# A change to a kernel

A Trainium2 kernel in raw Bass. Each change is traced through the code before it is run; then its result is given, and at the end why.

## The inputs

From the reference program:

~~~python
kernel_name = 'mk_xattn_seq_d4_seqx_r4_2c7375'
~~~

The reference program's inputs, by name, type and shape:

~~~text
x: float32 [4, 1024, 256]
ctx_1024: float32 [4, 64, 256]
L0_xattn_W_qkv: float32 [768, 256]
L0_xattn_b_qkv: float32 [768]
L0_xattn_W_o: float32 [256, 256]
L0_xattn_b_o: float32 [256]
L0_xattn_ln_gamma: float32 [256]
L0_xattn_ln_beta: float32 [256]
L1_xattn_sa_ln_g: float32 [256]
L1_xattn_sa_ln_b: float32 [256]
L1_xattn_sa_in_w: float32 [768, 256]
L1_xattn_sa_in_b: float32 [768]
L1_xattn_sa_out_w: float32 [256, 256]
L1_xattn_sa_out_b: float32 [256]
L1_xattn_ca_q_ln_g: float32 [256]
L1_xattn_ca_q_ln_b: float32 [256]
L1_xattn_ca_kv_ln_g: float32 [256]
L1_xattn_ca_kv_ln_b: float32 [256]
L1_xattn_ca_in_w: float32 [768, 256]
L1_xattn_ca_in_b: float32 [768]
L1_xattn_ca_out_w: float32 [256, 256]
L1_xattn_ca_out_b: float32 [256]
L1_xattn_moe_ln_g: float32 [256]
L1_xattn_moe_ln_b: float32 [256]
L1_xattn_router_w: float32 [8, 256]
L1_xattn_router_b: float32 [8]
L1_xattn_e_fc1_w: float32 [8, 1024, 256]
L1_xattn_e_fc1_b: float32 [8, 1024]
L1_xattn_e_fc2_w: float32 [8, 256, 1024]
L1_xattn_e_fc2_b: float32 [8, 256]
L2_xattn_enc_in_w: float32 [768, 256]
L2_xattn_enc_in_b: float32 [768]
L2_xattn_enc_out_w: float32 [256, 256]
L2_xattn_enc_out_b: float32 [256]
L2_xattn_enc_ff1_w: float32 [1024, 256]
L2_xattn_enc_ff1_b: float32 [1024]
L2_xattn_enc_ff2_w: float32 [256, 1024]
L2_xattn_enc_ff2_b: float32 [256]
L2_xattn_enc_n1_s: float32 [256]
L2_xattn_enc_n1_b: float32 [256]
L2_xattn_enc_n2_s: float32 [256]
L2_xattn_enc_n2_b: float32 [256]
L2_xattn_enc_rel: float32 [256, 16]
L2_xattn_dec_sa_in_w: float32 [768, 256]
L2_xattn_dec_sa_in_b: float32 [768]
L2_xattn_dec_sa_out_w: float32 [256, 256]
L2_xattn_dec_sa_out_b: float32 [256]
L2_xattn_dec_ca_in_w: float32 [768, 256]
L2_xattn_dec_ca_in_b: float32 [768]
L2_xattn_dec_ca_out_w: float32 [256, 256]
L2_xattn_dec_ca_out_b: float32 [256]
L2_xattn_dec_ff1_w: float32 [1024, 256]
L2_xattn_dec_ff1_b: float32 [1024]
L2_xattn_dec_ff2_w: float32 [256, 1024]
L2_xattn_dec_ff2_b: float32 [256]
L2_xattn_dec_n1_s: float32 [256]
L2_xattn_dec_n1_b: float32 [256]
L2_xattn_dec_n2_s: float32 [256]
L2_xattn_dec_n2_b: float32 [256]
L2_xattn_dec_n3_s: float32 [256]
L2_xattn_dec_n3_b: float32 [256]
L2_xattn_dec_rel_self: float32 [256, 16]
L2_xattn_dec_rel_cross: float32 [256, 16]
L3_xattn_ln1_g: float32 [256]
L3_xattn_ln1_b: float32 [256]
L3_xattn_sa_wq: float32 [256, 256]
L3_xattn_sa_bq: float32 [256]
L3_xattn_sa_wk: float32 [256, 256]
L3_xattn_sa_bk: float32 [256]
L3_xattn_sa_wv: float32 [256, 256]
L3_xattn_sa_bv: float32 [256]
L3_xattn_sa_wo: float32 [256, 256]
L3_xattn_sa_bo: float32 [256]
L3_xattn_ln2_g: float32 [256]
L3_xattn_ln2_b: float32 [256]
L3_xattn_ca_wq: float32 [256, 256]
L3_xattn_ca_bq: float32 [256]
L3_xattn_ca_wk: float32 [256, 256]
L3_xattn_ca_bk: float32 [256]
L3_xattn_ca_wv: float32 [256, 256]
L3_xattn_ca_bv: float32 [256]
L3_xattn_ca_wo: float32 [256, 256]
L3_xattn_ca_bo: float32 [256]
L3_xattn_ln3_g: float32 [256]
L3_xattn_ln3_b: float32 [256]
L3_xattn_fc1_w: float32 [256, 1024]
L3_xattn_fc1_b: float32 [1024]
L3_xattn_fc2_w: float32 [1024, 256]
L3_xattn_fc2_b: float32 [256]
~~~

## The kernel

This version passes the check below. Parts that the changes do not touch are left out, as marked.

~~~python
from contextlib import ExitStack
import numpy as np
import concourse.bass as bass
from concourse import mybir
F32 = mybir.dt.float32
BF16 = mybir.dt.bfloat16
F16 = mybir.dt.float16
U32 = mybir.dt.uint32
ALU = mybir.AluOpType
ACT = mybir.ActivationFunctionType
AX = mybir.AxisListType
P = 128
D = 256
KT = D // P
H = 16
DK = D // H
HT = P // DK
B = 4
SQ = 1024
SC = 64
NT = B * SQ // P
TB = SQ // P
# ... lines 23 to 25 left out
CH = 512
SCALE = DK ** -0.5
PIECES = 6
KS = PIECES * DK
Q_PART = (0, 0, 0, 1, 1, 2)
K_PART = (0, 1, 2, 0, 1, 0)
VW = 3 * DK + 1
# ... lines 33 to 37 left out
        self.sem, self.base, self.total = sem, 0, 0
    def at(self, n):
        return self.base + n
# ... lines 41 to 53 left out
class Phase:
# ... lines 55 to 63 left out
    def sb(self, name, shape, dt=F32):
        return self.ctx.enter_context(self.nc.sbuf_tensor(f"{self.name}_{name}", shape, dt))
    def ps(self, name, shape, dt=F32):
        return self.ctx.enter_context(self.nc.psum_tensor(f"{self.name}_{name}", shape, dt))
    def sig(self, name, total):
        return self.signals(name, total)
def load_all(eng, pairs, loaded):
    for dst, src in pairs:
        eng.dma_start(dst, src).then_inc(loaded.sem, 16)
# ... lines 73 to 75 left out
def vector_statistics(eng, x, rows, tiles, raw, moments, stats_done, moments_step):
# ... lines 77 to 82 left out
    eng.tensor_tensor(spread, mean_e, mean_o, ALU.subtract).then_inc(moments_step.sem, 1)
# ... lines 84 to 103 left out
def transpose_phase(nc, signals, name, x, hT, consts, rows, tiles, cols=None, eps=1e-5):
    ident = consts["ident"]
    with Phase(nc, signals, name) as ph:
# ... lines 107 to 117 left out
        with nc.Block() as block:
# ... lines 119 to 123 left out
            def _(eng):
# ... lines 125 to 127 left out
                def body(t):
                    for u in range(2):
                        eng.wait_ge(stored.sem, stored.at(t + (u + 1)))
                        if norm:
                            eng.tensor_scalar(nrm[u][0:rows, :], x[0:rows, t + u, :],
                                              moments[0:rows, 0, bass.ds(t + u, 1)], rstd[0:rows, bass.ds(t + u, 1)],
                                              ALU.subtract, ALU.mult).then_inc(ready.sem, 1)
                        else:
                            eng.tensor_copy(nrm[u][0:rows, :], x[0:rows, t + u, :]).then_inc(ready.sem, 1)
                pairs(eng, tiles, body)
            @block.tensor
            def _(eng):
                def body(t):
                    for u in range(2):
                        eng.wait_ge(ready.sem, ready.at(t + (u + 1)))
                        eng.wait_ge(stored.sem, stored.at(t + (u + 1)))
                        for k in range(KT):
                            mm = eng.transpose(psT[u][:, k, 0:rows], nrm[u][0:rows, k * P:(k + 1) * P],
                                               ident[0:rows, 0:rows])
                        mm.then_inc(turned.sem, 1)
                pairs(eng, tiles, body)
            @block.scalar
            def _(eng):
                eng.sem_inc(stored.sem, 2)
                def body(t):
                    for u in range(2):
                        eng.wait_ge(turned.sem, turned.at(t + (u + 1)))
                        for k in range(KT):
                            dst = hT[:, k, bass.ds((t + u) * rows, rows)]
                            if norm:
                                act = eng.activation(dst, psT[u][:, k, 0:rows], ACT.Identity,
                                                     bias=cols[1][:, k:k + 1], scale=cols[0][:, k:k + 1])
                            else:
                                act = eng.activation(dst, psT[u][:, k, 0:rows], ACT.Copy)
                        act.then_inc(stored.sem, 1)
                pairs(eng, tiles, body)
def output_norm_phase(nc, signals, name, x, consts, gain_row, shift_row, eps):
    with Phase(nc, signals, name) as ph:
# ... lines 166 to 174 left out
        with nc.Block() as block:
            @block.sync
            def _(eng):
                eng.dma_start(gain[:], gain_row.partition_broadcast(P)).then_inc(loaded.sem, 16)
                eng.dma_start(shift[:], shift_row.partition_broadcast(P)).then_inc(loaded.sem, 16)
# ... lines 180 to 187 left out
            def _(eng):
                vector_statistics(eng, x, P, NT, raw, moments, stats_done, moments_step)
                eng.wait_ge(rstd_done.sem, rstd_done.at(2))
                with eng.Fori(0, NT) as t:
                    eng.tensor_scalar(x[:, t, :], x[:, t, :], moments[:, 0, bass.ds(t, 1)], rstd[:, bass.ds(t, 1)],
                                      ALU.subtract, ALU.mult).then_inc(ready.sem, 1)
# ... lines 194 to 197 left out
def context_heads_phase(nc, signals, name, sT, w_k, w_v, b_k, b_v, consts, Kbd, Vbd, rope=None):
    n_k = KT * (2 if rope else 1)
    with Phase(nc, signals, name) as ph:
# ... lines 201 to 211 left out
        cleared = ph.sig("cleared", 1)
# ... lines 213 to 216 left out
        with nc.Block() as block:
# ... lines 218 to 225 left out
            def _(eng):
                src = sT[:, :, :].rearrange("p k (b c) -> p (k b) c", c=SC)
# ... lines 228 to 247 left out
            def _(eng):
# ... lines 249 to 254 left out
                eng.wait_ge(cleared.sem, cleared.at(1))
                for b in range(B):
                    for s in range(2):
                        rows = slice(s * SC, (s + 1) * SC)
                        src = psV[b][rows, :].rearrange("p (j s d) -> p j s d", s=2, d=DK)[:, :, s, :]
                        eng.activation(Vbd[rows, b, :, s * (DK + 1):s * (DK + 1) + DK], src, ACT.Copy)
            @block.vector
            def _(eng):
# ... lines 263 to 265 left out
                eng.memset(Vbd[SC:P, :, :, PW - 1:PW], 1.0).then_inc(cleared.sem, 1)
# ... lines 267 to 280 left out
                else:
                    eng.sem_inc(turned.sem, 1)
# ... lines 283 to 290 left out
def cross_attention_phase(nc, signals, name, hT, x, rows, tiles, w_q, b_q, w_o, b_o, Kbd, Vbd, consts,
# ... lines 292 to 296 left out
    with Phase(nc, signals, name) as ph:
# ... lines 298 to 313 left out
        psO = ph.ps("psO", [P, 512])
# ... lines 315 to 327 left out
        p_ready = ph.sig("probs_ready", n)
# ... lines 329 to 349 left out
        with nc.Block() as block:
# ... lines 351 to 359 left out
            def _(eng):
                def transpose_probs(b, s, half):
                    u, tile = (s - 1) % 2, b * tiles + (s - 1)
                    if s >= 2 or half:
                        eng.wait_ge(p_turned.sem, p_turned.at(tile * 2 + half))
# ... lines 365 to 371 left out
                def batch(b):
                    for s in range(tiles + 4):
# ... lines 374 to 394 left out
                        if 1 <= s <= tiles:
                            eng.wait_ge(p_ready.sem, p_ready.at(b * tiles + s))
                            transpose_probs(b, s, 0)
                        if 2 <= s <= tiles + 1:
# ... lines 399 to 402 left out
                            for j in range(H // 2):
                                mm = eng.matmul(psO[0:rows, j * PW:(j + 1) * PW], pT[u][:, j, 0:rows],
# ... lines 405 to 431 left out
            def _(eng):
                def turn_probs(b, s, half):
                    u, tile = (s - 1) % 2, b * tiles + (s - 1)
                    eng.wait_ge(p_psum.sem, p_psum.at(tile * 2 + half + 1))
                    eng.activation(pT[u][:, half * 4:half * 4 + 4, 0:rows], psT[:, :, 0:rows], ACT.Copy)\
# ... lines 437 to 441 left out
                def batch(b):
                    for s in range(tiles + 4):
# ... lines 444 to 454 left out
                        if s < tiles:
                            u, tile = s % 2, b * tiles + s
                            eng.wait_ge(s_less.sem, s_less.at(tile + 1))
                            eng.activation(sc[u][0:rows], sc[u][0:rows], ACT.Exp).then_inc(p_ready.sem, 1)
                        if 3 <= s <= tiles + 2:
# ... lines 460 to 463 left out
                            eng.activation(cT[u][:, :, 0:rows],
                                           psC[:, :, 0:rows],
                                           ACT.Copy).then_inc(ct_ready.sem, 1)
# ... lines 467 to 470 left out
            def _(eng):
                eng.wait_ge(loaded.sem, loaded.at(n_load))
                def batch(b):
                    for s in range(tiles + 4):
# ... lines 475 to 489 left out
                        if s < tiles:
# ... lines 491 to 494 left out
                            src = psS
                            if bias:
# ... lines 497 to 501 left out
                                src = sc[u]
                            eng.tensor_reduce(top[u][0:rows], src[0:rows], AX.X, ALU.max).then_inc(s_top.sem, 1)
                            eng.wait_ge(s_top.sem, s_top.at(tile + 1))
                            eng.tensor_tensor(sc[u][0:rows], src[0:rows],
                                              top[u][0:rows].unsqueeze(2).to_broadcast([rows, H, SC]),
                                              ALU.subtract).then_inc(s_less.sem, 1)
                        if 2 <= s <= tiles + 1:
                            u, tile = s % 2, b * tiles + (s - 2)
                            got = psO[0:rows, 0:H * (DK + 1)].rearrange("p (h d) -> p h d", d=DK + 1)
# ... lines 511 to 525 left out
def self_heads_phase(nc, signals, name, hT, w_q, w_k, w_v, b_q, b_k, b_v, consts, Qd, Kd, Vd, rope=None):
    n_r = 2 if rope else 1
    ITEMS = []
    for half in range(2):
        ITEMS += [("qk", half, t, kind) for t in range(KT) for kind in range(2)]
        ITEMS += [("v", half, j, 0) for j in range(4)]
    n_qk, n_v = 8, 8
    index, seen = [], {"qk": 0, "v": 0}
    for item in ITEMS:
        index.append(seen[item[0]])
        seen[item[0]] += 1
    with Phase(nc, signals, name) as ph:
# ... lines 538 to 540 left out
        Vst = ph.sb("Vst", [P, B * H, TB, VW + 1], BF16)
        bq_scaled = ph.sb("bq_scaled", [P, KT])
        hS = [ph.sb(f"hS{u}", [P, KT, CH]) for u in range(2)]
        y = [ph.sb(f"y{u}", [P, CH]) for u in range(2)]
        y2 = [ph.sb(f"y2{u}", [P, CH]) for u in range(2)] if rope else None
        rest = [ph.sb(f"rest{u}", [P, CH]) for u in range(2)]
        piece = [ph.sb(f"piece{u}", [P, 3, CH], BF16) for u in range(2)]
        vrest = [ph.sb(f"vrest{u}", [P, H, DK]) for u in range(2)]
        psQ = [[ph.ps(f"psQ{u}{r}", [P, CH]) for r in range(n_r)] for u in range(2)]
# ... lines 550 to 572 left out
        def vst(b, j, part):
            return Vst[:, bass.ds(b * H, H), j, part * DK:(part + 1) * DK]
        with nc.Block() as block:
            @block.sync
            def _(eng):
                for dst, src in ((w[0], w_q), (w[1], w_k)):
                    for r in range(n_r):
                        eng.dma_start(dst[r][:], src[r]).then_inc(loaded.sem, 16)
                eng.dma_start(wv[:], w_v).then_inc(loaded.sem, 16)
                eng.dma_start(bv[:], b_v).then_inc(loaded.sem, 16)
                with eng.Fori(0, B) as b:
                    for half in range(2):
                        eng.dma_start(hS[half][:], hT[:, :, bass.ds(b * SQ + half * CH, CH)])\
                           .then_inc(staged[half].sem, 16)
                    for n, (what, half, t, kind) in enumerate(ITEMS):
                        if what == "qk":
                            g = b * n_qk + index[n]
# ... lines 590 to 592 left out
                            if index[n] == n_qk - 1:
                                eng.wait_ge(v_low.sem, v_low.at(b * n_v + n_v))
                            dst = (Kd if kind else Qd)[:, bass.ds(b * D + t * P, P), half * CH:(half + 1) * CH]
                            eng.dma_start(dst.rearrange("r p c -> p r c"), piece[index[n] % 2][:])\
                               .then_inc(written[index[n] % 2].sem, 16)
# ... lines 598 to 604 left out
            def _(eng):
                eng.wait_ge(loaded.sem, loaded.at(n_load))
                with eng.Fori(0, B) as b:
                    for n, (what, half, t, kind) in enumerate(ITEMS):
                        i = index[n]
                        if n % 8 == 0:
                            eng.wait_ge(staged[half].sem, staged[half].at(b * 16 + 16))
                        if what == "qk":
                            if i >= 2:
                                eng.wait_ge(qk_read.sem, qk_read.at(b * n_qk + (i - 1)))
                            for r in range(n_r):
                                for k in range(KT):
                                    mm = eng.matmul(psQ[i % 2][r][:], w[kind][r][:, k, t * P:(t + 1) * P],
                                                    hS[half][:, k, :], start=(k == 0), stop=(k == KT - 1))
                            mm.then_inc(qk_psum.sem, 1)
                        else:
# ... lines 621 to 623 left out
                            for k in range(KT):
                                mm = eng.matmul(psV[i % 2][:, 0:D], hS[half][:, k, t * P:(t + 1) * P], wv[:, k, :],
# ... lines 626 to 629 left out
            def _(eng):
# ... lines 631 to 633 left out
                with eng.Fori(0, B) as b:
                    for n in range(len(ITEMS) + 1):
                        if n < len(ITEMS):
                            what, half, t, kind = ITEMS[n]
                            i = index[n]
# ... lines 639 to 645 left out
                            if what == "v":
                                eng.wait_ge(v_psum.sem, v_psum.at(b * n_v + (i + 1)))
                                src = psV[i % 2][:, 0:D].rearrange("p (h d) -> p h d", d=DK)
                                eng.activation(vst(b, i, 0), src, ACT.Copy).then_inc(v_high.sem, 1)
                        if n >= 1:
                            what, half, t, kind = ITEMS[n - 1]
                            i = index[n - 1]
                            if what == "qk":
# ... lines 654 to 656 left out
                                eng.activation(piece[i % 2][:, 1, :], rest[i % 2][:], ACT.Copy).then_inc(mid.sem, 1)
                            else:
                                eng.wait_ge(v_rest.sem, v_rest.at(b * n_v + (i + 1)))
                                eng.activation(vst(b, i, 1), vrest[i % 2][:], ACT.Copy).then_inc(v_mid.sem, 1)
                    batch_over(eng, b)
            @block.vector
            def _(eng):
                with eng.Fori(0, B) as b:
                    for n, (what, half, t, kind) in enumerate(ITEMS):
                        i = index[n]
                        u = i % 2
                        if what == "qk":
                            g = b * n_qk + i
                            if rope:
                                cos, sin = rope[kind]
                                bias = b_k if kind else b_q
                                cs = slice(half * CH, (half + 1) * CH)
# ... lines 674 to 688 left out
                            eng.tensor_tensor(rest[u][:], y[u][:], piece[u][:, 0, :], ALU.subtract)\
                               .then_inc(rested.sem, 1)
                        else:
# ... lines 692 to 694 left out
                            eng.tensor_tensor(vrest[u][:], psV[u][:, 0:D].rearrange("p (h d) -> p h d", d=DK),
                                              vst(b, i, 0), ALU.subtract).then_inc(v_rest.sem, 1)
                    batch_over(eng, b)
            @block.gpsimd
            def _(eng):
                eng.memset(Vst[:, :, :, 3 * DK:VW + 1], 1.0)
                with eng.Fori(0, B) as b:
                    for n in range(len(ITEMS) + 1):
                        if n < len(ITEMS) and ITEMS[n][0] == "qk" and rope:
                            i = index[n]
                            eng.wait_ge(qk_read.sem, qk_read.at(b * n_qk + (i + 1)))
                            eng.tensor_tensor(y[i % 2][:], y[i % 2][:], y2[i % 2][:], ALU.add).then_inc(y_ready.sem, 1)
                        if n >= 1:
                            i = index[n - 1]
                            u = i % 2
                            if ITEMS[n - 1][0] == "qk":
# ... lines 711 to 713 left out
                                eng.tensor_tensor(piece[u][:, 2, :], rest[u][:], piece[u][:, 1, :], ALU.subtract)\
                                   .then_inc(low.sem, 1)
                            else:
                                eng.wait_ge(v_mid.sem, v_mid.at(b * n_v + (i + 1)))
                                eng.tensor_tensor(vst(b, i, 2), vrest[u][:], vst(b, i, 1), ALU.subtract)\
                                   .then_inc(v_low.sem, 1)
                    batch_over(eng, b)
def near_blocks_phase(nc, signals, name, q_rel, k_rel, far, mask_q, mask_k, q_near, k_near):
    HN = 17
    with Phase(nc, signals, name) as ph:
# ... lines 724 to 729 left out
        with nc.Block() as block:
# ... lines 731 to 739 left out
            def _(eng):
                done = 0
                far_b = far_sb[:].unsqueeze(2).to_broadcast([P, HN, 2 * P])
                mask_b = mask[:].unsqueeze(1).to_broadcast([P, HN, 2 * P])
                for side in range(2):
                    eng.wait_ge(loaded.sem, loaded.at(48 if side == 0 else 80))
                    eng.tensor_tensor(rel[:], rel[:], far_b, ALU.subtract).then_inc(step.sem, 1)
                    eng.wait_ge(step.sem, step.at(done + 1))
                    eng.tensor_tensor(rel[:], rel[:], mask_b, ALU.add).then_inc(step.sem, 1)
                    eng.wait_ge(step.sem, step.at(done + 2))
                    eng.tensor_copy((k_near[0] if side else q_near)[:], rel[:]).then_inc(step.sem, 1)
                    eng.wait_ge(step.sem, step.at(done + 3))
                    done += 3
                for piece in range(2):
                    src = rel if piece == 0 else rest
                    eng.tensor_tensor(rest[:], src[:], k_near[piece][:], ALU.subtract).then_inc(step.sem, 1)
                    eng.wait_ge(step.sem, step.at(done + 1))
                    eng.tensor_copy(k_near[piece + 1][:], rest[:]).then_inc(step.sem, 1)
                    eng.wait_ge(step.sem, step.at(done + 2))
                    done += 2
def self_attention_phase(nc, signals, name, Qd, Kd, Vd, cx, consts, causal, near=None):
    KB = SQ // P
    LOAD_AHEAD = 2
    RING = 4
    def max_units(qt):
        end = (qt + 1) * P if causal else SQ
        return [("A", qt, hf, min(CH, end - hf * CH)) for hf in range(2) if end > hf * CH]
    units = [m for qt in range(KB) for m in max_units(qt)]
    per_step = -(-(len(units) + 2) // 6)
# ... lines 769 to 781 stand in the diff
    nA = len(units)
    def q_from(kt):
        return kt * P if causal else 0
    def banks(lo, hi):
        return [(max(lo, c * CH), min(hi, (c + 1) * CH)) for c in range(2) if min(hi, (c + 1) * CH) > max(lo, c * CH)]
    with Phase(nc, signals, name) as ph:
        Qs = [ph.sb(f"Qs{r}", [KS + 1, SQ], BF16) for r in range(RING)]
        Ks = [ph.sb(f"Ks{r}", [KS + 1, SQ], BF16) for r in range(RING)]
        Pf = [ph.sb(f"Pf{r}", [P, SQ]) for r in range(4)]
        Pl = [ph.sb(f"Pl{r}", [P, SQ], F16) for r in range(4)]
        Vs = [ph.sb(f"Vs{r}", [P, TB, VW + 1], BF16) for r in range(RING)]
        oT = ph.sb("oT", [VW, SQ])
        mxp = ph.sb("mxp", [P, KB, 2])
        mx = ph.sb("mx", [P, KB], BF16)
        rden = [ph.sb(f"rden{u}", [P, 4]) for u in range(2)]
        psA = [ph.ps(f"psA{u}", [P, CH]) for u in range(2)]
        psB = [ph.ps(f"psB{u}", [P, SQ]) for u in range(2)]
        psO = ph.ps("psO", [P, SQ])
        HEADS = B * H
        padded = ph.sig("heads_padded", 48)
        cleared = ph.sig("cleared", 1)
        prep = ph.sig("prepared", 3)
        q_loaded = [ph.sig(f"head_loaded{r}", 16 * 13 * ((HEADS + LOAD_AHEAD - r + RING - 1) // RING)) for r in range(RING)]
        a_psum = ph.sig("unit_in_psum", nA + 2 + HEADS * NU + 2)
        a_read = ph.sig("unit_read", 2 + nA + 2 + HEADS * NU + 2)
# ... lines 807 to 815 stand in the diff
        def each_head(eng, body):
            with eng.Fori(0, B) as b:
                with eng.Fori(0, H // RING) as quarter:
                    hq = quarter * RING
                    for r in range(RING):
                        body(b * H + hq + r, hq + r, r)
        with nc.Block() as block:
            @block.sync
            def _(eng):
                def load(g, r):
                    for dst, src, parts in ((Qs, Qd, Q_PART), (Ks, Kd, K_PART)):
                        for n, part in enumerate(parts):
                            eng.dma_start(dst[r][n * DK:(n + 1) * DK, :], src[part, bass.ds(g * DK, DK), :])\
                               .then_inc(q_loaded[r].sem, 16)
                    eng.dma_start(Vs[r][:], Vd[bass.ds(g, 1)].rearrange("g p j c -> (g p) j c"))\
                       .then_inc(q_loaded[r].sem, 16)
                for dram in (Qd, Kd):
                    eng.dma_start(dram[:, B * D:B * D + LOAD_AHEAD * DK, :], dram[:, 0:LOAD_AHEAD * DK, :])\
                       .then_inc(padded.sem, 16)
                eng.dma_start(Vd[B * H:B * H + LOAD_AHEAD], Vd[0:LOAD_AHEAD]).then_inc(padded.sem, 16)
                for g in range(LOAD_AHEAD):
# ... lines 837 to 843 stand in the diff
                    eng.wait_ge(q_loaded[r].sem, q_loaded[r].at(q_loaded[r].total))
            @block.tensor
            def _(eng):
                def unit(m, n, count, r_next, h_next):
                    bank = psA[n % 2]
                    eng.wait_ge(a_read.sem, a_read.at(count + 1))
                    if m[0] == "A":
                        _, qt, hf, width = m
                        add = []
                        if near:
                            q_near, _, wide, per_head = near
                            for blk in ((qt - 1, qt) if wide else (qt,)):
                                if blk >= 0 and hf * CH <= blk * P < hf * CH + width:
                                    add.append(blk)
                        mm = eng.matmul(bank[:, 0:width], Qs[r_next][0:KS, qt * P:(qt + 1) * P],
                                        Ks[r_next][0:KS, hf * CH:hf * CH + width], start=True, stop=not add)
                        for blk in add:
                            at = (blk - qt + 1) * P if wide else 0
                            src = q_near[:, bass.ds(h_next, 1), at:at + P].rearrange("p h c -> p (h c)") \
                                if per_head else q_near[:, at:at + P]
                            mm = eng.matmul(bank[:, blk * P - hf * CH:blk * P - hf * CH + P], consts["identb"][:],
                                            src, start=False, stop=(blk == add[-1]))
                    elif m[0] == "C":
                        for j in range(4):
                            q = m[1] * 4 + j
                            mm = eng.matmul(bank[:, j * (DK + 1):(j + 1) * (DK + 1)], oT[:, q * P:(q + 1) * P],
                                            consts["combine"][:], start=True, stop=True)
                    else:
                        for j in range(4):
                            q = m[1] * 4 + j
# ... lines 874 to 897 stand in the diff
                eng.wait_ge(maxed.sem, maxed.at(1))
                for n in range(2):
                    unit(("M", n), nA + n, nA + n, 0, 0)
                def body(g, h, r):
                    nxt = (r + 1) % RING
                    it = (g - r) if r < RING - 1 else (g + 1)
                    eng.wait_ge(q_loaded[nxt].sem,
                                q_loaded[nxt].at(it * (16 * 13 // RING) + 16 * 13))
                    n = 0
                    for kt in range(KB):
                        if kt == 0:
                            eng.wait_ge(a_read.sem, a_read.at(g * NU + (nA + 2 + 2)))
                        eng.wait_ge(p_ready.sem, p_ready.at(g * KB + (kt + 1)))
                        k_near, wide, per_head = (near[1], near[2], near[3]) if near else ([], False, False)
                        for lo, up in banks(q_from(kt), SQ):
                            near_end = (kt + 2) * P if wide else (kt + 1) * P
                            adds = banks(max(lo, kt * P), min(up, near_end)) if k_near else []
                            mm = eng.matmul(psB[kt % 2][:, lo:up], Ks[r][:, kt * P:(kt + 1) * P], Qs[r][:, lo:up],
                                            start=True, stop=not adds)
                            for lo2, up2 in adds:
                                for piece in k_near:
                                    at = lo2 - kt * P
                                    src = piece[:, bass.ds(h, 1), at:at + up2 - lo2].rearrange("p h c -> p (h c)") \
                                        if per_head else piece[:, at:at + up2 - lo2]
# ... lines 922 to 961 stand in the diff
                    eng.memset(Ks[r][KS:KS + 1, :], 1.0)
                eng.memset(mxp[:], NEG).then_inc(prep.sem, 1)
# ... lines 964 to 977 stand in the diff
                        eng.wait_ge(inverse.sem, inverse.at(g_out * 2 + (m[1] + 1)))
# ... lines 979 to 1012 stand in the diff
        bo = ph.sb("bo", [1, D])
        cs = [ph.sb(f"cs{u}", [P, D]) for u in range(2)]
        cT = [ph.sb(f"cT{u}", [P, KT, P]) for u in range(2)]
        psC = [ph.ps(f"psC{u}", [P, KT, P]) for u in range(2)]
        psY = [ph.ps(f"psY{u}", [P, D]) for u in range(2)]
        loaded = ph.sig("weights_loaded", 32)
        staged = ph.sig("context_staged", NT)
        c_psum = ph.sig("context_transposed", NT)
        c_ready = ph.sig("context_turned", NT)
        y_psum = ph.sig("output_in_psum", NT)
        y_added = ph.sig("output_added", NT)
        with nc.Block() as block:
            @block.sync
            def _(eng):
                eng.dma_start(wo[:], w_o).then_inc(loaded.sem, 16)
                eng.dma_start(bo[:], b_o).then_inc(loaded.sem, 16)
            @block.gpsimd
            def _(eng):
                with eng.Fori(0, B) as b:
                    for j in range(TB):
# ... lines 1033 to 1061 left out
            def _(eng):
                with eng.Fori(0, B) as b:
                    for j in range(TB):
# ... lines 1065 to 1067 left out
                        eng.activation(cT[j % 2][:], psC[j % 2][:], ACT.Copy).then_inc(c_ready.sem, 1)
# ... lines 1069 to 1076 left out
def router_phase(nc, signals, name, hT, gates, w_r, b_r, consts):
    chunks = NT * P // CH
    with Phase(nc, signals, name) as ph:
        wr = ph.sb("wr", [P, KT, E])
        br = ph.sb("br", [E, 1])
        lT = [ph.sb(f"lT{u}", [E, CH]) for u in range(2)]
# ... lines 1083 to 1087 left out
        psL = [ph.ps(f"psL{u}", [P, CH]) for u in range(2)]
# ... lines 1089 to 1091 left out
        l_ready = ph.sig("logits_biased", chunks)
# ... lines 1093 to 1096 left out
        with nc.Block() as block:
# ... lines 1098 to 1103 left out
            def _(eng):
                eng.wait_ge(loaded.sem, loaded.at(48))
                for c in range(chunks + 1):
                    if c < chunks:
                        if c >= 2:
                            eng.wait_ge(l_ready.sem, l_ready.at(c - 1))
                        for k in range(KT):
                            mm = eng.matmul(psL[c % 2][0:E, :], wr[:, k, :], hT[:, k, c * CH:(c + 1) * CH],
                                            start=(k == 0), stop=(k == KT - 1))
                        mm.then_inc(l_psum.sem, 1)
                    if c >= 1:
                        u = (c - 1) % 2
                        eng.wait_ge(l_ready.sem, l_ready.at(c))
# ... lines 1117 to 1122 left out
            def _(eng):
                eng.wait_ge(loaded.sem, loaded.at(48))
                for c in range(chunks):
# ... lines 1126 to 1128 left out
                    eng.activation(lT[c % 2][:], psL[c % 2][0:E, :], ACT.Identity, bias=br[:], scale=1.0)\
                       .then_inc(l_ready.sem, 1)
# ... lines 1131 to 1133 left out
            def _(eng):
# ... lines 1135 to 1159 left out
                eng.tensor_tensor(m[2][:], m[1][:], m[0][:], ALU.subtract).then_inc(step.sem, 1)
# ... lines 1161 to 1171 left out
def feed_forward_phase(nc, signals, name, hT, x, rows, tokens, experts, w_1, w_2, b_1, b_2, func, consts, gates=None):
    cw = min(CH, tokens)
# ... lines 1174 to 1177 left out
    with Phase(nc, signals, name) as ph:
# ... lines 1179 to 1183 left out
        ps1 = [ph.ps(f"ps1{i}", [P, CH]) for i in range(4)]
# ... lines 1185 to 1194 left out
        def each_chunk(eng, body):
            def chunk_loop(e, v):
                if chunks == UC:
                    for u in range(UC):
                        body(e, v, e * chunks + u, u, u)
                else:
                    with eng.Fori(0, chunks // UC) as pair:
                        c = pair * UC
                        for u in range(UC):
                            body(e, v, e * chunks + c + u, c + u, u)
# ... lines 1205 to 1211 left out
        with nc.Block() as block:
# ... lines 1213 to 1230 left out
            def _(eng):
                eng.sem_inc(y_psum.sem, OUT_FREE)
                if experts > 1:
                    eng.sem_inc(expert_done.sem, UE)
                def body(e, v, n, c, u):
                    eng.wait_ge(loaded[v].sem, loaded[v].at((e - v) * (64 // UE) + 64))
                    for m in range(FT):
                        eng.wait_ge(h_ready.sem, h_ready.at(n * FT + (m + 1)))
                        for k in range(KT):
                            mm = eng.matmul(ps1[m % 4][:, 0:cw], w1[v][:, k, m * P:(m + 1) * P],
                                            hT[:, k, bass.ds(c * cw, cw)], start=(k == 0), stop=(k == KT - 1))
                        mm.then_inc(h_psum.sem, 1)
                    for j in range(tpc):
                        eng.wait_ge(y_added.sem, y_added.at(n * tpc + (j + 1)))
                        eng.matmul(ps2[j % 2][0:rows, 0:D], consts["ones"][0:1, 0:rows], b2[v][:], start=True, stop=False)
                        for m in range(FT):
                            if j == 0:
                                eng.wait_ge(h_ready.sem, h_ready.at(n * FT + (m + 1 + H_FREE)))
                            mm = eng.matmul(ps2[j % 2][0:rows, 0:D], h1[u][:, m, j * rows:(j + 1) * rows], w2[v][:, m, :],
                                            start=False, stop=(m == FT - 1))
                        mm.then_inc(y_psum.sem, 1)
                if experts == 1:
                    each_chunk(eng, body)
                else:
                    with eng.Fori(0, experts // UE) as group:
                        e0 = group * UE
                        for v in range(UE):
                            with eng.Fori(0, chunks // UC) as pair:
                                c = pair * UC
                                for u in range(UC):
                                    body(e0 + v, v, (e0 + v) * chunks + c + u, c + u, u)
                            eng.drain().then_inc(expert_done.sem, 1)
            @block.scalar
            def _(eng):
                eng.sem_inc(h_ready.sem, H_FREE)
                def body(e, v, n, c, u):
                    eng.wait_ge(y_psum.sem, y_psum.at(n * tpc + tpc))
                    for m in range(FT):
                        eng.wait_ge(h_psum.sem, h_psum.at(n * FT + (m + 1)))
                        eng.activation(h1[u][:, m, :], ps1[m % 4][:, 0:cw], func, bias=b1[v][:, m:m + 1], scale=1.0)\
                           .then_inc(h_ready.sem, 1)
                each_chunk(eng, body)
            @block.vector
            def _(eng):
                eng.sem_inc(y_added.sem, Y_FREE)
                def body(e, v, n, c, u):
                    for j in range(tpc):
                        eng.wait_ge(y_psum.sem, y_psum.at(n * tpc + (j + 1 + OUT_FREE)))
                        eng.wait_ge(y_added.sem, y_added.at(n * tpc + (j + Y_FREE)))
                        xt = x[0:rows, c * tpc + j, :]
                        if gates is None:
                            eng.tensor_tensor(xt, xt, ps2[j % 2][0:rows, 0:D], ALU.add).then_inc(y_added.sem, 1)
                        else:
                            gate = gates[:, c * tpc + j, bass.ds(e, 1)]
                            eng.scalar_tensor_tensor(xt, ps2[j % 2][0:rows, 0:D], gate, xt, ALU.mult, ALU.add)\
                               .then_inc(y_added.sem, 1)
                each_chunk(eng, body)
def build(nc, d, places, out):
    with ExitStack() as ctx:
        def sb(name, shape, dt=F32):
            return ctx.enter_context(nc.sbuf_tensor(name, shape, dt))
# ... lines 1292 to 1297 left out
        Qd = nc.dram_tensor("q_pieces", [3, B * D + 2 * DK, SQ], BF16)
        Kd = nc.dram_tensor("k_pieces", [3, B * D + 2 * DK, SQ], BF16)
        Vd = nc.dram_tensor("v_pieces", [B * H + 2, P, TB, VW + 1], BF16)
        cT = sb("contextT", [P, KT, B * SC])
        consts = {"ident": sb("ident", [P, P]), "ones": sb("ones", [1, P]), "head_rows": sb("head_rows", [P, HT]),
                  "minus_half": sb("minus_half", [P, NT]),
                  "identb": sb("identb", [P, P], BF16), "combine": sb("combine", [VW, DK + 1])}
# ... lines 1305 to 1342 left out
                cross_attention_phase(nc, signals, name + "at", hT_from, x_to, rows, tiles,
                                      [weights(name + "_wq" + tag[r]) for r in pair],
                                      [cols(name + "_bq" + tag[r]) for r in pair], weights(name + "_wo"),
                                      d[name + "_bo"], Kbd, Vbd, consts, bias=bias, rope=rope and rope[0])
        def self_attention(name, causal, near=None, rope=None):
# ... lines 1348 to 1354 left out
            self_attention_phase(nc, signals, name + "at", Qd, Kd, Vd, cx, consts, causal, near)
# ... lines 1356 to 1371 left out
        with ExitStack() as encoder:
# ... lines 1373 to 1380 left out
            with ExitStack() as tables:
                q_near = tables.enter_context(nc.sbuf_tensor("q_near", [P, H + 1, 2 * P], BF16))
# ... lines 1383 to 1392 left out
        with ExitStack() as rotary:
            turn = {}
            for part in ("q_cos", "q_sin", "k_cos", "k_sin"):
                turn[part] = rotary.enter_context(nc.sbuf_tensor("turn_" + part, [P, SQ], F32))
            mask = [rotary.enter_context(nc.sbuf_tensor("diagonal_" + part, [P, P], BF16)) for part in "qk"]
            with Phase(nc, signals, "L3l") as ph:
                mask_f = [ph.sb("mask_" + part, [P, P]) for part in "qk"]
                loaded = ph.sig("weights_loaded", 16 * 6)
                with nc.Block() as block:
                    @block.sync
                    def _(eng):
                        for part, tile in turn.items():
                            eng.dma_start(tile[:], d["turn_" + part]).then_inc(loaded.sem, 16)
# ... lines 1406 to 1441 left out
        for i, part in enumerate("qkv"):
# ... lines 1443 to 1455 left out
    for part in range(3):
# ... lines 1457 to 1486 left out
    for name, part in (("L2e", "enc"), ("L2", "dec")):
# ... lines 1488 to 1494 left out
    at, to, near = np.arange(P)[:, None], np.arange(SC)[None, :], np.arange(2 * P)[None, :]
# ... lines 1496 to 1508 left out
    for part in ("sa", "ca"):
# ... lines 1510 to 1538 left out
~~~

## The check

Each version is built for the chip and then run in the instruction-level simulator with its race detector on. The run must end, and the outputs must be finite and agree with the reference within bounds. A version can fail by a data race, a semaphore race, a deadlock, NaN or inf, wrong values, a read of memory that it has not written, or a refusal by the build. The simulator fills memory that was never written with NaN and refuses most reads of bytes that still belong to an earlier tile.

## Change 1, to the kernel above

~~~diff
--- before.py
+++ after.py
@@ -769,13 +769,13 @@
     plan = [[] for _ in range(KB)]
     queue = list(units)
     for s in range(6):
-        take = per_step - (2 if s == 1 else 0)
-        if s == 1:
+        take = per_step - (2 if s == 3 else 0)
+        if s == 3:
             plan[s] += [("C", 0), ("C", 1)]
         plan[s] += queue[:take]
         queue = queue[take:]
     assert not queue
-    plan[KB - 1] = [("M", 0), ("M", 1)]
+    plan[6] = [("M", 0), ("M", 1)]
     flat = [m for s in plan for m in s]
     NU = len(flat)
     assert NU % 2 == 0
@@ -807,9 +807,10 @@
         maxed = ph.sig("maxima_ready", HEADS + 1)
         b_psum = ph.sig("scores_in_psum", LOAD_AHEAD * KB + HEADS * KB)
         p_ready = ph.sig("probs_ready", 2 + HEADS * KB)
-        l_vec = ph.sig("low_probs_vector", HEADS * KB)
-        o_read = ph.sig("context_read", 1 + HEADS)
-        pv_done = ph.sig("key_tile_used", 4 + HEADS * KB)
+        l_vec = ph.sig("low_probs_vector", 1 + HEADS * KB // 2)
+        l_pool = ph.sig("low_probs_pool", 1 + HEADS * KB // 2)
+        o_read = ph.sig("context_read", HEADS + 1)
+        pv_done = ph.sig("key_tile_used", 2 + 2 + HEADS * KB)
         inverse = ph.sig("context_inverse", 2 * (HEADS + 1))
         def hi(t, lo, hi_):
             return Pf[t][:].bitcast(BF16).rearrange("p (q two) -> p q two", two=2)[:, lo:hi_, 1]
@@ -837,7 +838,7 @@
                     load(g, g)
                 eng.wait_ge(padded.sem, padded.at(48))
                 def body(g, h, r):
-                    eng.wait_ge(b_psum.sem, b_psum.at(g * KB + (KB + 1)))
+                    eng.wait_ge(b_psum.sem, b_psum.at(g * KB + (KB + 3)))
                     load(g + LOAD_AHEAD, (r + LOAD_AHEAD) % RING)
                 each_head(eng, body)
                 for r in range(RING):
@@ -874,24 +875,28 @@
                             mm = eng.matmul(bank[0:1, j * P:(j + 1) * P], mx[:, q:q + 1], consts["identb"][:],
                                             start=True, stop=True)
                     mm.then_inc(a_psum.sem, 1)
-                def values(g, r, kt):
-                    t = kt % 4
-                    if kt == 0:
+                def values(g, r, kt, part):
+                    if part:
+                        l_ready = l_pool if kt % 2 else l_vec
+                        eng.wait_ge(l_ready.sem, l_ready.at(g * (KB // 2) + (kt // 2 + 1)))
+                    elif kt == 2:
                         eng.wait_ge(o_read.sem, o_read.at(g + 1))
-                    lhs = Vs[r][:, kt, 0:VW]
-                    last = banks(q_from(kt), SQ)[-1]
-                    for part in range(2):
-                        if part:
-                            eng.wait_ge(l_vec.sem, l_vec.at(g * KB + (kt + 1)))
-                        for lo, up in banks(q_from(kt), SQ):
-                            src = Pl[t][:, lo:up] if part else hi(t, lo, up)
-                            final = KB - 1 if (not causal or lo >= CH) else CH // P - 1
-                            mm = eng.matmul(psO[0:VW, lo:up], lhs, src, start=(kt == 0 and part == 0),
-                                            stop=(kt == final and part == 1))
-                    mm.then_inc(pv_done.sem, 1)
+                    v = (kt - 2) % KB
+                    lhs = Vs[r if kt >= 2 else (r - 1) % RING][:, v, 0:VW]
+                    for lo, up in banks(q_from(v), SQ):
+                        src = Pl[v % 4][:, lo:up] if part else hi(v % 4, lo, up)
+                        final = KB - 1 if (not causal or lo >= CH) else CH // P - 1
+                        mm = eng.matmul(psO[0:VW, lo:up], lhs, src, start=(v == 0 and part == 0),
+                                        stop=(v == final and part == 1))
+                    if part:
+                        mm.then_inc(pv_done.sem, 1)
                 eng.sem_inc(b_psum.sem, LOAD_AHEAD * KB)
-                eng.sem_inc(pv_done.sem, 4)
+                eng.sem_inc(pv_done.sem, 2)
                 eng.wait_ge(prep.sem, prep.at(3))
+                eng.wait_ge(cleared.sem, cleared.at(1))
+                for c in range(2):
+                    eng.matmul(psO[0:VW, c * CH:(c + 1) * CH], Vs[RING - 1][:, KB - 1, 0:VW],
+                               hi(KB // 2 - 1, c * CH, (c + 1) * CH), start=True, stop=(causal and c == 0))
                 eng.wait_ge(q_loaded[0].sem, q_loaded[0].at(16 * 13))
                 for n, m in enumerate(units):
                     unit(m, n, n, 0, 0)
@@ -922,40 +927,70 @@
                                     mm = eng.matmul(psB[kt % 2][:, lo2:up2], consts["identb"][:], src,
                                                     start=False, stop=(piece is k_near[-1]))
                         mm.then_inc(b_psum.sem, 1)
-                        for m in plan[kt]:
-                            if m == ("M", 0):
-                                eng.wait_ge(maxed.sem, maxed.at(g + 2))
-                            if m == ("C", 0):
-                                eng.wait_ge(o_read.sem, o_read.at(g + 1))
-                            unit(m, nA + 2 + n, g * NU + (nA + 2 + n), nxt, h + 1)
-                            n += 1
-                        if kt >= 1:
-                            eng.wait_ge(p_ready.sem, p_ready.at(g * KB + (kt + 2)))
-                            values(g, r, kt - 1)
-                    eng.wait_ge(p_ready.sem, p_ready.at(g * KB + (KB + 2)))
-                    values(g, r, KB - 1)
+                        first, then = (plan[kt][0:2], plan[kt][2:]) if kt < 6 else ([], [])
+                        for todo, part in ((first, 0), (then, 1)):
+                            for m in todo:
+                                if m == ("C", 0):
+                                    eng.wait_ge(o_read.sem, o_read.at(g + 1))
+                                unit(m, nA + 2 + n, g * NU + (nA + 2 + n), nxt, h + 1)
+                                n += 1
+                            values(g, r, kt, part)
+                        if kt == 6:
+                            eng.wait_ge(maxed.sem, maxed.at(g + 2))
+                            for m in plan[kt]:
+                                unit(m, nA + 2 + n, g * NU + (nA + 2 + n), nxt, h + 1)
+                                n += 1
                 each_head(eng, body)
+                for kt in range(2):
+                    eng.wait_ge(p_ready.sem, p_ready.at(HEADS * KB + (kt + 1)))
+                    for part in range(2):
+                        values(HEADS, 0, kt, part)
                 eng.wait_ge(o_read.sem, o_read.at(HEADS + 1))
                 for n in range(2):
                     unit(("C", n), nA + n, nA + 2 + HEADS * NU + n, 0, 0)
             @block.scalar
             def _(eng):
                 eng.sem_inc(p_ready.sem, 2)
-                eng.wait_ge(cleared.sem, cleared.at(1))
-                eng.sem_inc(o_read.sem, 1)
+                def copy_context(g):
+                    eng.wait_ge(pv_done.sem, pv_done.at(g * KB + 4))
+                    eng.wait_ge(a_psum.sem, a_psum.at(g * NU + (nA + 2 + flat.index(("C", 1)) + 1 - NU)))
+                    eng.activation(oT[:], psO[0:VW, :], ACT.Copy).then_inc(o_read.sem, 1)
+                def shift_row(count, half, r_next):
+                    eng.wait_ge(a_psum.sem, a_psum.at(count + 1))
+                    eng.activation(Qs[r_next][KS:KS + 1, half * CH:(half + 1) * CH], psA[half][0:1, :], ACT.Copy)\
+                       .then_inc(a_read.sem, 1)
+                for half in range(2):
+                    shift_row(nA + half, half, 0)
                 def body(g, h, r):
                     for kt in range(KB):
+                        if kt == 2:
+                            copy_context(g)
                         eng.wait_ge(b_psum.sem, b_psum.at(g * KB + (kt + 1 + LOAD_AHEAD * KB)))
                         eng.wait_ge(pv_done.sem, pv_done.at(g * KB + (kt + 1)))
                         lo = q_from(kt)
                         eng.activation(Pf[kt % 4][:, lo:SQ], psB[kt % 2][:, lo:SQ], ACT.Exp).then_inc(p_ready.sem, 1)
-                    eng.wait_ge(pv_done.sem, pv_done.at(g * KB + (KB + 4)))
-                    eng.wait_ge(a_psum.sem, a_psum.at(g * NU + (nA + 2 + flat.index(("C", 1)) + 1)))
-                    eng.activation(oT[:], psO[0:VW, :], ACT.Copy).then_inc(o_read.sem, 1)
+                        if kt == 6:
+                            for half in range(2):
+                                shift_row(g * NU + (nA + 2 + nA + 2 + half), half, (r + 1) % RING)
                 each_head(eng, body)
+                copy_context(HEADS)
+            def rests(eng, g, kt, done):
+                eng.wait_ge(p_ready.sem, p_ready.at(g * KB + (kt + 3)))
+                eng.wait_ge(pv_done.sem, pv_done.at(g * KB + (kt + 1)))
+                lo = q_from(kt)
+                eng.tensor_tensor(Pl[kt % 4][:, lo:SQ], Pf[kt % 4][:, lo:SQ], hi(kt % 4, lo, SQ),
+                                  ALU.subtract).then_inc(done.sem, 1)
             @block.gpsimd
             def _(eng):
-                eng.memset(oT[:], 1.0).then_inc(cleared.sem, 1)
+                for t in (2, 3):
+                    eng.memset(Pf[t][:], 1.0)
+                    eng.memset(Pl[t][:], 1.0)
+                eng.memset(Vs[RING - 1][:], 1.0).then_inc(cleared.sem, 1)
+                eng.sem_inc(l_pool.sem, 1)
+                def body(g, h, r):
+                    for kt in range(1, KB, 2):
+                        rests(eng, g, kt, l_pool)
+                each_head(eng, body)
             @block.vector
             def _(eng):
                 for r in range(RING):
@@ -964,14 +999,15 @@
                 eng.wait_ge(prep.sem, prep.at(1))
                 eng.sem_inc(a_read.sem, 2)
                 eng.sem_inc(prep.sem, 2)
-                def unit(m, n, count, g_next, r_next, g_out):
+                eng.sem_inc(l_vec.sem, 1)
+                def unit(m, n, count, g_out):
                     bank = psA[n % 2]
                     eng.wait_ge(a_psum.sem, a_psum.at(count + 1))
                     if m[0] == "A":
                         _, qt, hf, width = m
                         eng.tensor_reduce(mxp[:, qt, hf:hf + 1], bank[:, 0:width], AX.X, ALU.max)\
                            .then_inc(a_read.sem, 1)
-                    elif m[0] == "C":
+                    else:
                         got = bank[:, 0:4 * (DK + 1)].rearrange("p (j d) -> p j d", d=DK + 1)
                         rd = rden[m[1]]
                         eng.reciprocal(rd[:], got[:, :, DK]).then_inc(inverse.sem, 1)
@@ -979,34 +1015,27 @@
                         dst = cx[:, bass.ds(g_out, 1), m[1] * 4:m[1] * 4 + 4, :].rearrange("p g j d -> p (g j) d")
                         eng.tensor_tensor(dst, got[:, :, 0:DK], rd[:].unsqueeze(2).to_broadcast([P, 4, DK]),
                                           ALU.mult).then_inc(a_read.sem, 1)
-                    else:
-                        eng.tensor_copy(Qs[r_next][KS:KS + 1, m[1] * CH:(m[1] + 1) * CH], bank[0:1, :])\
-                           .then_inc(a_read.sem, 1)
                 def maxima(count, g_next):
                     eng.wait_ge(a_read.sem, a_read.at(count))
                     eng.tensor_reduce(mx[:], mxp[:], AX.X, ALU.max, negate=True).then_inc(maxed.sem, 1)
                     eng.wait_ge(maxed.sem, maxed.at(g_next + 1))
                 for n, m in enumerate(units):
-                    unit(m, n, n, 0, 0, 0)
+                    unit(m, n, n, 0)
                 maxima(nA + 2, 0)
-                for n in range(2):
-                    unit(("M", n), nA + n, nA + n, 0, 0, 0)
                 def body(g, h, r):
                     n = 0
                     for kt in range(KB):
-                        for m in plan[kt]:
-                            if m == ("M", 0):
-                                maxima(g * NU + (nA + 2 + n + 2), g + 1)
-                            unit(m, nA + 2 + n, g * NU + (nA + 2 + n), g + 1, (r + 1) % RING, g)
-                            n += 1
-                        eng.wait_ge(p_ready.sem, p_ready.at(g * KB + (kt + 3)))
-                        eng.wait_ge(pv_done.sem, pv_done.at(g * KB + (kt + 1)))
-                        lo = q_from(kt)
-                        eng.tensor_tensor(Pl[kt % 4][:, lo:SQ], Pf[kt % 4][:, lo:SQ], hi(kt % 4, lo, SQ),
-                                          ALU.subtract).then_inc(l_vec.sem, 1)
+                        if kt == 6:
+                            maxima(g * NU + (nA + 2 + nA + 2 + 2), g + 1)
+                        else:
+                            for m in plan[kt]:
+                                unit(m, nA + 2 + n, g * NU + (nA + 2 + n), g)
+                                n += 1
+                        if kt % 2 == 0:
+                            rests(eng, g, kt, l_vec)
                 each_head(eng, body)
                 for n in range(2):
-                    unit(("C", n), nA + n, nA + 2 + HEADS * NU + n, 0, 0, HEADS)
+                    unit(("C", n), nA + n, nA + 2 + HEADS * NU + n, HEADS)
 def output_phase(nc, signals, name, cx, x, w_o, b_o, consts):
     with Phase(nc, signals, name) as ph:
         wo = ph.sb("wo", [P, KT, D])
~~~

### Trace

1. The diff, hunk by hunk.
 - Plan: C units move from step 1 to step 3; M units move from step 7 to step 6.
 - Signals: `l_vec` is halved, `l_pool` is new, and the totals of `o_read` and `pv_done` are rewritten.
 - Sync: the load wait goes from KB+1 to KB+3.
 - Tensor: `values` takes a part and lags two steps (v = kt-2, across heads). Dummy matmuls fill `psO`. The tail runs steps 0 and 1 of head HEADS.
 - Scalar: `copy_context` runs at kt 2 and `shift_row` (the M reads of `psA`) at kt 6.
 - Pool: memsets of `Pf[2..3]`, `Pl[2..3]` and `Vs[3]`, plus the odd `rests`.
 - Vector: M reads removed, `maxima` at kt 6, only even `rests`.

2. Plan. KB=8. Causal: nA=12, per_step=3, queue takes 3,3,3,1,2,0, and NU=16. Full: nA=16, takes 3,3,3,1,3,3, and NU=20. `assert not queue` holds in both. M0 sits at flat index nA+2, so its count is g*NU+nA+2+nA+2, as `shift_row` writes it. Both nA and NU are even, so M half uses `psA[half]`. The order of the A and C units is fixed by the same list on both engines.

3. Totals. `pv_done`: 2 + 512 + 2 in the tail, equal to 2+2+HEADS*KB. `o_read`: copies for g=0..64, 65. `l_vec` and `l_pool`: 1+256 each. `a_read`: 2 from the vector sem_inc, nA units, 2 initial M, HEADS*NU, 2 final. `p_ready`: 2+512. All match the declarations.

4. Does `values` read probabilities that exist? At step kt the score wait is `p_ready.at(g * KB + (kt + 1))`; with the initial 2 this covers exps through tile kt-2. At kt=0, g=1 it needs 9: 2 plus seven exps, tiles 0..6 of head 0, and v=6 is read. Part 1 at step 2, g=0 waits `l_vec` ≥ 2 (initial 1, then tile 0). Step 3 waits `l_pool` ≥ 2 (tile 1). Step 0 of g=1 waits `l_vec` ≥ 5, tiles 0,2,4,6. The tail waits 257 on each, the full total. Correct.

5. Is a slot overwritten early? Step kt leaves `pv_done` at 2+g*8+kt+1. Exp of tile kt waits g*8+kt+1, which is step kt-2, tile kt-4, the last user of `Pf[kt%4]`. `rests` waits for the same count before writing `Pl[kt%4]`. The old `rests` read of `Pf` is ordered too, since part 1 waited for it before raising `pv_done`. In `rests`, Pool and vector write different Pl slots (odd and even).

6. Who writes the dummy bytes? At g=0, steps 0 and 1 read `Vs[3]` columns 6 and 7, `Pf[2]`, `Pf[3]`, `Pl[2]`, `Pl[3]`. Pool memsets all of them, and tensor waits `cleared.at(1)` first. The increment sits on the last memset; each Q7 core takes instructions in order and completion needs all eight cores, so by the Trainium skill's GPSIMD page the earlier memsets are finished too. The dummy start matmuls cover both banks of `psO`, so `oT[:]` is fully written by `copy_context(0)` before the first C. Sums are positive, so `reciprocal` stays finite. In the causal case bank 0 stops at once and bank 1 stops at v=7, part 1; in the full case both stop at v=7.

7. `psO` and `oT` hand-over. `copy_context(g)` waits `pv_done` ≥ g*8+4, step 1 of head g, hence tile 7 of head g-1. Tensor next writes `psO` at step 2 part 0, after `o_read.at(g + 1)`. So scalar reads and tensor writes never meet in those banks. `oT` is rewritten after the a_psum count of the previous C1: for causal g=1, 16+14+10+1-16=25, and C1 of head 0 has count 14+10=24, so 25 is its completion. Correct.

8. `Vs` ring. Head g-2's slot is refilled by load(g+2). Its last reader is step 1 of head g-1. The wait g*8+11, less the initial 16, equals (g-1)*8+3: score kt=2 of head g-1, issued after step 1. Matmuls complete in program order, by the Trainium skill's TensorE page. For g=1 the wait is 19, covering dummy reads of `Vs[3]`. Correct.

9. `a_read` is now raised by scalar and vector. Can A1 of the next head pass on A0's increment in place of M1's, while scalar still reads `psA[1]`? A1's own count could be met that way. However, at kt == 0 tensor waits `a_read.at(g * NU + (nA + 2 + 2))` before issuing any unit of the head. Only units through M1 then exist, so every increment, M1's included, is needed. The race closes on that retained line. It also orders `Qs[nxt]` row 96 before its score read.

10. The same question for the final C1. Its count could be met by C0 instead of M1. Tensor first waits `o_read.at(HEADS + 1)`, raised by `copy_context(HEADS)`, which follows `shift_row` of the last head on the scalar queue. The Trainium skill calls ACT strict FIFO, though issue order alone is not completion. A firmer link exists: the last exp waits b_psum for step 7, which does not include M1's read. The claim therefore rests on in-order execution of two ACT instructions that both read PSUM; a long copy finishing ahead of an earlier short one has no support in a FIFO pipeline.

11. `mx` and `maxima`. The wait at kt 6 is g*NU+2nA+6: 2 plus every unit before this head's M0. Tensor issues M only after `maxed.at(g + 2)`, so the count is exact. It includes the former M reads, so tensor has finished with the old `mx`. M1's unit wait is already satisfied before M0 is issued.

12. Deadlock, middle head. Scalar at kt 2 needs tensor step 1; step 1 needs vector's units of kt 0 and 1 and Pool's tile 7 of the previous head. Vector's `rests(g,0)` needs exp 0, which precedes the copy. Tensor step 2 waits `o_read`, and scalar needs only step 1 for it. Vector's third unit of kt 2 is issued after values part 0. `rests(g,2)` needs exp 2, whose score is issued by then. At kt 6 scalar waits for M, tensor needs `maxed`, and vector computes it before `rests(g,6)`. Step 7 needs exp 5 and Pool's tile 5, both earlier. No cycle.

13. Operand legality. Pool touches SBUF only. Scalar copies PSUM partition 0 to `Qs` partition 96, a quadrant start, in bf16. PSUM allocation is unchanged at 2+4+2 banks. `r` is a Python integer, so `(r - 1) % RING` indexes properly; r=0 gives 3.

14. No fault was established. The riskiest access is the reuse of `psA[1]` after scalar's M1 read, closed by the kt == 0 wait on `a_read`; the final C1 is the weaker link, closed through `o_read`. The forecast is a pass.

Verdict before the run: it passes the check (chance of passing: 85 in 100).

### Result

The version passed the check.

## Why change 1 passed

A near version failed with a data race:

~~~text
RaceCondition: Single-core race (core 0)
READ(L1saat_Pf2) without proper synchronization with prior op WRITE(L1saat_Pf2) which is Activation instruction #1051, but this READ is only synchronized with Activation instructions through #1050.
Prior Instruction I-3418 : ACT Activation wait:S[key_tile_used]>=R[Activation_tmp_3415] out=[dt.float32@L1saat_Pf2_set:[[1024, 128], [1, 1024]]] in=[dt.float32@L1saat_psB0_set:[[1024, 128], [1, 1024]], 0, 1, 0] func=ActivationFunctionType.Exp  update:S[probs_ready]++1
[cut]
~~~

From that version to this one:

~~~diff
--- before.py
+++ after.py
@@ -943,4 +943,5 @@
                 each_head(eng, body)
                 for kt in range(2):
+                    eng.wait_ge(p_ready.sem, p_ready.at(HEADS * KB + (kt + 1)))
                     for part in range(2):
                         values(HEADS, 0, kt, part)
~~~

The easiest break is the new tail. Inside a head, part 0 of `values` reads `Pf` with no `p_ready` wait of its own, relying on the score wait `p_ready.at(g * KB + (kt + 1))`. With the initial 2, that covers exps through tile kt-2, exactly the `v` being read. At step 7 of head 63 it asks for 512, so 510 exps, the last being tile 5.

The tail issues no scores, so that wait must be repeated: `p_ready.at(HEADS * KB + (kt + 1))`. It asks for 513 at kt=0 (511 exps, tile 6, `Pf[2]`) and 514 at kt=1 (512 exps, tile 7, `Pf[3]`).

The near version lacks only that line. Its message names a read of `L1saat_Pf2` against an ACT `Exp` write into `L1saat_Pf2`, numbered one past what the reader had waited for. That is likely the tail's part 0 read of tile 6; the message does not print the reader. The `l_vec` wait comes only before part 1, too late for part 0.

The rule, from the message, is that a read on another engine needs proper synchronization with the write, here a semaphore wait covering it. The Trainium skill's architecture page likewise says engines synchronize only through semaphores.

The trace in hindsight. Step 4 decided the probability reads, and its counts recompute: 9 for head 1 step 0, and 257 on `l_vec` and `l_pool` in the tail. No step's conclusion is false, though step 10's "A firmer link exists" is not borne out: the wait it names leaves out M1's read, as its own sentence says. Step 4 closes the tail only for part 1: "The tail waits 257 on each" does not order the part 0 read of `Pf`, and the tail's `p_ready` wait is never quoted. That line is the one the near version lacked. Step 9's doubt about `psA[1]` closes in the code: nA+4+g*NU needs every increment through M1. Step 10 left its final C1 doubt resting on ACT order; the result settles it for the simulator only, and the chip is not run.

To carry over. When a software pipeline is lagged across iterations and drained in a tail, check that every wait the loop body took for another instruction, here the score's `p_ready` wait, is repeated in the tail before the first read that relied on it, unless a wait already passed covers that read.
